# Normalised tokens through a top-half gated MLP, shared and routed experts

A Trainium2 kernel in raw Bass, and a series of changes to it. Each change is traced through the code, then its result is given.

The kernel walks four blocks of 512 tokens, and in each block a sequence of weight granules of 128 rows by up to 512 columns, held in a ring of six slots. In the first block every weight granule is split into a high and a low part by ScalarE and Pool and stored to DRAM by the sync queue; later blocks load the split parts back. TensorE forms nearly every product from three matmuls over the parts into eight PSUM banks, and ScalarE and VectorE read the banks out. VectorE and ScalarE together find, bit by bit, the threshold in `thr` that keeps the larger half of the gate values, and VectorE masks with it. Every engine runs its own program, so counted semaphores such as `bank_filled`, `bank_emptied`, `search`, `counted` and `lo_ready` carry all order between them.

## The inputs

The reference program's inputs, by name, type and shape:

~~~text
L0_attn_x: float32 [4, 512, 1024]
L0_attn_w_gate: float32 [2752, 1024]
L0_attn_w_up: float32 [2752, 1024]
L0_attn_w_down: float32 [1024, 2752]
L0_ffn_gate_w: float32 [1024, 8]
L0_ffn_up_w: float32 [1024, 2048]
L0_ffn_down_w: float32 [2048, 1024]
L0_ffn_fc1_w: float32 [1024, 512]
L0_ffn_fc2_w: float32 [512, 1024]
L0_ffn_expert_w: float32 [512, 512]
L0_ffn_ln_gamma: float32 [1024]
L0_ffn_ln_beta: float32 [1024]
~~~

## The kernel

This version passes the check below. Parts that the changes do not touch are left out, as marked.

~~~python
from contextlib import ExitStack
import numpy as np
import concourse.bass as bass
from concourse import mybir
F32 = mybir.dt.float32
F32R = mybir.dt.float32r
I32 = mybir.dt.int32
U8 = mybir.dt.uint8
BF16 = mybir.dt.bfloat16
I16 = mybir.dt.int16
ALU = mybir.AluOpType
ACT = mybir.ActivationFunctionType
AX = mybir.AxisListType
P = 128
N = 512
TOKENS, HID = 2048, 1024
GATED, SHARED, LATENT, EXPERTS = 2752, 2048, 512, 8
KEPT = GATED - GATED // 2
EPS = 1e-5
TILES = N // P
BLOCKS = TOKENS // N
HK = HID // P
LK = LATENT // P
GK = -(-GATED // P)
LAST = GATED - (GK - 1) * P
PAD = P - LAST
assert PAD == LAST
GC = -(-GATED // N)
TAIL = GATED - (GC - 1) * N
SC = SHARED // N
RING = 6
RAW = 4
LAG = 4
BITS = 31
STEPS = [(("gate", c), HK) for c in range(GC)]
# ... lines 36 to 40 left out
GROUPS = [GC - 2, GC - 1, *range(GC - 2)]
CHUNKS = [c for g in GROUPS for c in range(4 * g, min(4 * g + 4, GK))]
START, END, SET = {}, {}, {}
# ... lines 44 to 47 left out
GRANULES = _m
ENDS = sorted(END.values())
INNER = GRANULES - len(STEPS)
TURN_AFTER = [5, 9, 13, 17]
AHEAD = 4
TURN_LEAD = 5
FILLED, USE = {}, {}
USES = [0] * 8
def _fill(key, bank):
    FILLED[key] = len(FILLED)
    USE[key] = (bank, USES[bank])
    USES[bank] += 1
# ... lines 60 to 75 left out
FILLS = len(FILLED)
FIRST = [("token", 0), ("token", 1), ("weights", 0), ("token", 2), ("token", 3), ("weights", 1)]
# ... lines 78 to 81 left out
FIRST_FILLS = _m
FIRST_USES = [2, 2, 2, 2, 2, 2, 2, 2]
def filled(b, key):
    left_out = 2 * TILES if b == BLOCKS - 1 and key[:2] == ("out", 1) else 0
    return FIRST_FILLS + b * FILLS + FILLED[key] + 1 - left_out
def emptied(b, key):
    bank, use = USE[key]
    return bank, 1 + FIRST_USES[bank] + b * USES[bank] + use + 1
def released(b, m):
    return b * INNER + sum(1 for x in range(m + 1) if x not in ENDS)
UP0, OUT0, OUT1 = START[("up", 0)], START[("out", 0)], START[("out", 1)]
HIGH_FROM = {"latent": 0, "hidden": LK, "turn": LK + SC * TILES, "token": LK + SC * TILES + GK}
HIGHS = LK + SC * TILES + GK + 2 * TILES
def highs(b, kind, n):
    return 2 * TILES + b * HIGHS + HIGH_FROM[kind] + n
READ_AT = {END[name] + LAG: name for name, _ in STEPS if name[0] in ("gate", "latent", "routed", "shared")}
READ_UP_AT = {END[("up", g)] + (2 if g == GROUPS[-1] else LAG): ("up", g) for g in range(GC - 1)}
NV = TILES // 2
NS = TILES - NV
VECTOR_TILES, SCALAR_TILES = range(NV), range(NV, TILES)
SEARCH_AT = {END[("gate", GC - 1)] + LAG + 1: 0}
while len(SEARCH_AT) < BITS:
    _last = max(SEARCH_AT)
    SEARCH_AT[_last + 3] = len(SEARCH_AT)
SEARCH_FROM, SEARCH_END = min(SEARCH_AT), max(SEARCH_AT) + 3
MASK_AT = {max(SEARCH_END + 1 + i, END[("up", g)] + LAG + 1 if g < GC - 1 else 0): g
           for i, g in enumerate(GROUPS[:-1])}
MASK_AT[OUT0 + 3] = GROUPS[-1]
GATED_AT = {OUT0 - TURN_LEAD + c: c for c in range(GK)}
TURNED_AT = {OUT0 - TURN_LEAD + 3 + c: c for c in range(AHEAD)}
TURNED_AT.update({OUT0 + c: c for c in range(AHEAD, GK)})
assert len(GATED_AT) == GK and len(MASK_AT) == GC
READ_HIDDEN_AT = {END[("hidden", i)] + LAG: ("hidden", i) for i in range(SC)}
HIDDEN_AT = {END[("hidden", i)] + LAG + 1 + 2 * t: (i, t) for i in range(SC) for t in range(TILES)}
SQUARE_LAG = 2
BEHIND = RING - 1
GPSIMD_HI = list(range(SEARCH_FROM, OUT0))
NORM_AT = [OUT0 + 6 + 3 * t for t in range(TILES)]
TOKENS_AT = [OUT0 + 20, OUT0 + 21, OUT1 + 10, OUT1 + 14]
RESIDUAL_LOAD = [UP0 + 2, UP0 + 3, NORM_AT[0] + 3, NORM_AT[1] + 3]
TOKENS_LOAD = [OUT0 + 14, OUT0 + 15, OUT1 + 7, OUT1 + 11]
def scalar_his(m):
    return sum(1 for x in range(m + 1) if x not in GPSIMD_HI)
def granule_read(eng, granule_used, bank_filled, b, m):
    if m in ENDS:
        name = next(s for s in END if END[s] == m)
        eng.wait_ge(bank_filled, filled(b, (*name, TILES - 1)))
    else:
        eng.wait_ge(granule_used, released(b, m))
def slot_loads(b, m):
    g = b * GRANULES + m
    return 16 * len(range(GRANULES + (g - GRANULES) % RING, g + 1, RING))
MAG_STEPS = (GC - 1) + 4
def searched(k):
    return 1 + k * (3 + NV)
SEARCHES = searched(BITS) + TILES + 4
def program(nc, x, w_gate, w_up, w_down, up_w, down_w, fc1_w, expert_w, fc2_w, gamma, beta, routed_w, y):
    ctx = ExitStack()
    with ctx:
        def sb(name, shape, dt):
            return ctx.enter_context(nc.sbuf_tensor(name, shape, dt))
        def over(name, shape, dt, offset):
            return nc.alloc_sbuf_tensor_at(name, shape, dt, offset=offset)
        def sem(name):
            return ctx.enter_context(nc.semaphore(name))
        split_w = nc.dram_tensor("split_w", (GRANULES, P, 2, N), F32, kind="Internal").ap()
        size = GK * TILES * P * 4
# ... lines 149 to 166 left out
        tok = [sb(f"tok{i}", [P, HK, N], F32R) for i in range(2)]
        raw = sb("raw", [P, RAW, N], F32)
        w = sb("w", [P, RING, 2, N], F32R)
        positive = sb("positive", [P, GK, TILES, P], U8)
        gamma_all = sb("gamma_all", [P, HID], F32)
        beta_all = sb("beta_all", [P, HID], F32)
        ident = sb("ident", [P, P], F32)
        junk_v = sb("junk_v", [P, GK, P], BF16)
        junk_s = sb("junk_s", [P, GK, P], U8)
        thr = sb("thr", [P, TILES], F32)
        cand = sb("cand", [P, TILES], F32)
        cnt = sb("cnt", [P, TILES], F32)
        step = sb("step", [P, TILES], F32)
        taken = sb("taken", [P, TILES], I32)
        extra = sb("extra", [P, TILES], F32)
        most = sb("most", [P, 32], F32)
        most_t = sb("most_t", [P, 32], F32)
        ties = sb("ties", [P, 1], I32)
        neg = sb("neg", [P, TILES], F32)
        top = sb("top", [P, TILES, 8], F32)
        route = sb("route", [P, TILES], F32)
        stats = sb("stats", [P, TILES, 2, 6], F32)
        mv = sb("mv", [P, TILES, 2], F32)
        var = sb("var", [P, TILES], F32)
        std = sb("std", [P, TILES], F32)
        rstd = sb("rstd", [P, TILES], F32)
        banks = [ctx.enter_context(nc.psum_tensor(f"bank{i}", [P, N], F32)) for i in range(8)]
# ... lines 194 to 246 left out
        def split_slot_free(eng, m):
            eng.wait_ge(raw_loaded[m % RAW], 16 * (m // RAW + 1))
            if m >= RING:
                granule_read(eng, granule_used, bank_filled, 0, m - RING)
                eng.wait_ge(split_stored[m % RING], 16 * (m // RING))
        def rows_of(t):
            return rows[:, t % 2, :]
        block = ctx.enter_context(nc.Block())
        @block.sync
        def _(sp):
            def load_raw(m):
                src, width = source(m)
                if m == START[("routed", 0)]:
                    sp.wait_ge(routed_stored, 32)
                sp.dma_start(raw[:, m % RAW, 0:width], src).then_inc(raw_loaded[m % RAW], 16)
            def store_split(m):
                width = source(m)[1]
                sp.dma_start(split_w[m, :, :, 0:width],
                             w[:, m % RING, :, 0:width].bitcast(F32)).then_inc(split_stored[m % RING], 16)
            def load_split(g):
                m, r = g % GRANULES, g % RING
                width = source(m)[1]
                sp.dma_start(w[:, r, :, 0:width].bitcast(F32), split_w[m, :, :, 0:width]).then_inc(split_loaded[r], 16)
            def load_rows(b, t):
                sp.dma_start(rows_of(t), x[(b * TILES + t) * P:(b * TILES + t + 1) * P, :])\
                  .then_inc(rows_loaded[t % 2], 16)
            def store(b, i, t):
                s = slice(i * N, (i + 1) * N)
                bank, value = emptied(b, ("out", i, t))
                sp.wait_ge(bank_emptied[bank], value)
                sp.dma_start(y[(b * TILES + t) * P:(b * TILES + t + 1) * P, s], acc[:, t, s]).then_inc(stored, 16)
            for t in range(2):
                load_rows(0, t)
            for k in range(LK):
                sp.dma_start(expert_raw[:, k, :], expert_w[k * P:(k + 1) * P, :]).then_inc(first_loaded[k], 16)
                sp.dma_start(fc2_raw[:, k, :], fc2_w[k * P:(k + 1) * P, :]).then_inc(first_loaded[k], 16)
            for t in range(2, TILES):
                sp.wait_ge(bank_filled, FIRST_AT[("token", t - 2)] + 2)
                load_rows(0, t)
            for m in range(RAW):
                load_raw(m)
            sp.dma_start(gamma_all[:, :], gamma.to_broadcast([P, HID])).then_inc(consts_loaded, 16)
            sp.dma_start(beta_all[:, :], beta.to_broadcast([P, HID])).then_inc(consts_loaded, 16)
            for h in range(2):
                s = slice(h * N, (h + 1) * N)
                for t in range(LK):
                    sp.wait_ge(bank_emptied[4 + t], 2 + h)
                sp.dma_start(routed_w[:, s].rearrange("(k p) n -> p k n", p=P), acc[:, :, s]).then_inc(routed_stored, 16)
            for g in range(BLOCKS * GRANULES + BEHIND):
                if g < GRANULES:
                    sp.wait_ge(lo_ready, g + 1)
                    if g + RAW < GRANULES:
                        load_raw(g + RAW)
                    store_split(g)
                if g >= BEHIND and g - BEHIND + RING in range(GRANULES, BLOCKS * GRANULES):
                    b, m = divmod(g - BEHIND, GRANULES)
                    granule_read(sp, granule_used, bank_filled, b, m)
                    if b == 0:
                        sp.wait_ge(split_stored[m % RING], 16 * (m // RING + 1))
                    load_split(g - BEHIND + RING)
                if g - BEHIND in range(GRANULES - 1, BLOCKS * GRANULES, GRANULES):
                    for t in range(TILES):
                        store((g - BEHIND) // GRANULES, 1, t)
                if g not in range(GRANULES, GRANULES + BEHIND):
                    b, m = divmod(g if g < GRANULES else g - BEHIND, GRANULES)
                    for t in range(TILES):
                        if m == RESIDUAL_LOAD[t]:
                            if t < 2:
                                sp.wait_ge(bank_filled, filled(b, ("routed", 1, TILES - 1)))
                            else:
                                sp.wait_ge(apply_step, b * 4 * TILES + 4 * (t - 1))
                            load_rows(b, t)
                        if m == OUT1 + LAG + 2 + t:
                            store(b, 0, t)
                        if m == TOKENS_LOAD[t] and b + 1 < BLOCKS:
                            if t < 2:
                                sp.wait_ge(apply_step, b * 4 * TILES + 4 * (t + 3))
                            else:
                                sp.wait_ge(bank_filled, filled(b, ("token", t - 2, 1)))
                            load_rows(b + 1, t)
            sp.wait_ge(stored, 16 * (2 * TILES * BLOCKS + 1))
        @block.gpsimd
        def _(pool):
            pool.memset(ident[:, :], 0.0).then_inc(ident_ready, 1)
            pool.wait_ge(ident_ready, 1)
            pool.affine_select(out=ident[:, :], in_=ident[:, :], compare_op=ALU.not_equal, fill=1.0,
                               base=0, pattern=[[-1, P]], channel_multiplier=1).then_inc(ident_ready, 1)
            for h in range(2):
                for k in range(LK):
                    if h == 0:
                        pool.wait_ge(first_hi, 2 * k + 1)
                        pool.tensor_tensor(expert[1][:, k, :], expert_raw[:, k, :], expert[0][:, k, :],
                                           ALU.subtract).then_inc(first_lo, 1)
                        pool.wait_ge(first_hi, 2 * k + 2)
                    s = slice(h * N, (h + 1) * N)
                    pool.tensor_tensor(fc2[1][:, k, s], fc2_raw[:, k, s], fc2[0][:, k, s],
                                       ALU.subtract).then_inc(first_lo, 1)
            for b in range(BLOCKS):
                for m in range(GRANULES):
                    width = source(m)[1]
                    r = m % RING
                    words, hi, lo = raw[:, m % RAW, 0:width], w[:, r, 0, 0:width], w[:, r, 1, 0:width]
                    if b == 0:
                        if m in GPSIMD_HI:
                            split_slot_free(pool, m)
                            pool.tensor_scalar(hi, words, 1.0, 1.0, ALU.mult, ALU.mult).then_inc(gpsimd_hi, 1)
                            pool.wait_ge(gpsimd_hi, GPSIMD_HI.index(m) + 1)
                        else:
                            pool.wait_ge(hi_ready, scalar_his(m))
                        pool.tensor_tensor(lo, words, hi, ALU.subtract).then_inc(lo_ready, 1)
                    if m - SQUARE_LAG in HIDDEN_AT:
                        i, t = HIDDEN_AT[m - SQUARE_LAG]
                        pool.wait_ge(operand_hi, highs(b, "hidden", i * TILES + t + 1))
                        n = i % 2 * TILES + t
                        pool.tensor_tensor(squares[:, n, :], squares[:, n, :], squares[:, n, :],
                                           ALU.mult).then_inc(squared, 1)
                    if m in GATED_AT:
                        c = CHUNKS[GATED_AT[m]]
                        pool.wait_ge(masked, (b * GC + GROUPS.index(c // 4) + 1) * TILES)
                        if c == GK - 1:
                            pool.tensor_tensor(prod[:, c, :, LAST:P], prod[:, c, :, 0:LAST], mag[:, c, :, 0:LAST],
                                               ALU.mult).then_inc(doubled, 1)
                            pool.wait_ge(doubled, b + 1)
                        units = slice(0, P if c < GK - 1 else LAST)
                        pool.tensor_tensor(prod[:, c, :, units], prod[:, c, :, units], mag[:, c, :, units],
                                           ALU.mult).then_inc(prod_ready, 1)
        @block.scalar
        def _(act):
            def split(m):
                width = source(m)[1]
                r = m % RING
                split_slot_free(act, m)
                act.activation(w[:, r, 0, 0:width], raw[:, m % RAW, 0:width], ACT.Copy).then_inc(hi_ready, 1)
            def standard(e, t):
                act.wait_ge(norm_step, 5 * e + 5)
                act.activation(std[:, t:t + 1], var[:, t:t + 1], ACT.Sqrt).then_inc(std_ready, 1)
            def count(b, k, n, t):
                act.wait_ge(search, b * SEARCHES + searched(k) + 1)
                if k or n:
                    act.wait_ge(counted, (b * BITS + k) * NS + n)
                act.activation(junk_s[:, :, :], mag[:, :, t, :], ACT.Sign, scale=-1.0,
                               bias=cand[:, t:t + 1], accum_out=cnt[:, t:t + 1]).then_inc(counted, 1)
            def turn_tokens(t, fills):
                for h in range(2):
                    act.wait_ge(bank_filled, fills[h])
                    half = HK // 2
                    act.activation(tok[0][:, h * half:(h + 1) * half, t * P:(t + 1) * P],
                                   banks[2 * (t % 2) + h][:, :].rearrange("p (k n) -> p k n", n=P),
                                   ACT.Copy).then_inc(operand_hi, 1)
            def read_step(b, name):
                kind, i = name
                if kind == "routed" and i == 0:
                    act.wait_ge(stored, 16 * (b * 2 * TILES + 1))
                    act.wait_ge(route_ready, (b + 1) * (TILES + 1))
                for t in range(TILES):
                    bank = USE[(*name, t)][0]
                    if kind == "gate":
                        act.wait_ge(bank_filled, filled(b, (*name, t)))
                        if i < GC - 1:
                            act.activation(mag[:, 4 * i:4 * i + 4, t, :],
                                           banks[bank][:, :].rearrange("p (k n) -> p k n", n=P),
                                           ACT.Silu).then_inc(bank_emptied[bank], 1)
                        else:
                            act.activation(mag[:, GK - 2, t, :], banks[bank][:, 0:P], ACT.Silu).then_inc(silu_done, 1)
                            act.activation(mag[:, GK - 1, t, 0:LAST], banks[bank][:, P:P + LAST],
                                           ACT.Silu).then_inc(silu_done, 1)
                    if kind == "latent":
                        act.wait_ge(bank_filled, filled(b, (*name, t)))
                        act.activation(latent[0][:, t, :], banks[bank][:, :], ACT.Copy).then_inc(operand_hi, 1)
                    if kind == "hidden":
                        act.wait_ge(bank_filled, filled(b, (*name, t)))
                        act.activation(squares[:, i % 2 * TILES + t, :], banks[bank][:, :],
                                       ACT.Relu).then_inc(bank_emptied[bank], 1)
                    if kind == "routed":
                        act.wait_ge(bank_filled, filled(b, (*name, t)))
                        act.activation(acc[:, t, i * N:(i + 1) * N], banks[bank][:, :], ACT.Copy,
                                       scale=route[:, t:t + 1]).then_inc(bank_emptied[bank], 1)
            def square_hidden(b, i, t):
                bank, value = emptied(b, ("hidden", i, t))
                n = i % 2 * TILES + t
                act.wait_ge(bank_emptied[bank], value)
                act.activation(hidden[0][:, n, :], squares[:, n, :], ACT.Square).then_inc(operand_hi, 1)
            act.sem_inc(stored, 16)
            def first_parts(k):
                act.wait_ge(first_loaded[k], 32)
                act.activation(expert[0][:, k, :], expert_raw[:, k, :], ACT.Copy).then_inc(first_hi, 1)
                act.activation(fc2[0][:, k, :], fc2_raw[:, k, :], ACT.Copy).then_inc(first_hi, 1)
            def first_tokens(t):
                turn_tokens(t, [FIRST_AT[("token", t)] + 1, FIRST_AT[("token", t)] + 2])
# ... lines 436 to 447 left out
            for b in range(BLOCKS):
                for m in range(GRANULES):
# ... lines 450 to 466 left out
                    if m in TURNED_AT:
                        i = TURNED_AT[m]
                        c, bank = CHUNKS[i], USE[("turn", 0, i)][0]
                        act.wait_ge(bank_filled, filled(b, ("turn", 0, i)))
                        act.activation(prod_t[0][:, c, :], banks[bank][:, :], ACT.Copy).then_inc(operand_hi, 1)
        @block.tensor
        def _(pe):
            def product(out, left, right, first, last):
                pe.matmul(out, left[0], right[0], start=first, stop=False)
                pe.matmul(out, left[0], right[1], start=False, stop=False)
                return pe.matmul(out, left[1], right[0], start=False, stop=last)
            def wait_bank(b, key):
                bank, value = emptied(b, key)
                pe.wait_ge(bank_emptied[bank], value - 1)
            def turn_token(t):
                for h in range(2):
                    for k in range(HK // 2):
                        last = pe.transpose(banks[2 * (t % 2) + h][:, k * P:(k + 1) * P],
                                            rows_of(t)[:, (h * HK // 2 + k) * P:(h * HK // 2 + k + 1) * P], ident[:, :])
                    last.then_inc(bank_filled, 1)
            def turn_product(b, i):
                c, bank = CHUNKS[i], USE[("turn", 0, i)][0]
                wait_bank(b, ("turn", 0, i))
                pe.wait_ge(prod_ready, b * GK + i + 1)
                for t in range(TILES):
                    last = pe.transpose(banks[bank][:, t * P:(t + 1) * P], prod[:, c, t, :], ident[:, :])
                last.then_inc(bank_filled, 1)
            def granule(b, name, k, count):
                kind, i = name
# ... lines 496 to 498 left out
                if b == 0:
                    pe.wait_ge(lo_ready, m + 1)
                else:
                    pe.wait_ge(split_loaded[r], slot_loads(b, m))
# ... lines 503 to 514 left out
                for t in range(TILES):
# ... lines 516 to 533 left out
                    if k == count - 1:
                        last.then_inc(bank_filled, 1)
                if k < count - 1:
                    last.then_inc(granule_used, 1)
            for s in bank_emptied:
                pe.sem_inc(s, 1)
            pe.wait_ge(ident_ready, 2)
            for kind, i in FIRST:
# ... lines 542 to 547 left out
                else:
                    for k in range(LK):
                        pe.wait_ge(first_lo, 2 * LK + k + 1 if i else 2 * k + 2)
                        for t in range(LK):
                            if k == 0 and i:
# ... lines 553 to 555 left out
                            if k == LK - 1:
                                last.then_inc(bank_filled, 1)
            for b in range(BLOCKS):
                for name, count in STEPS:
# ... lines 560 to 572 left out
        def _(dve):
            def moments(e, t, src):
                dve.wait_ge(norm_step, 5 * e + 1)
                for h in range(2):
                    dve.bn_stats(stats[:, t, h, :], src[:, h * N:(h + 1) * N]).then_inc(norm_step, 1)
                dve.drain()
                dve.bn_aggr(mv[:, t, :], stats[:, t, :, :]).then_inc(norm_step, 1)
                dve.wait_ge(norm_step, 5 * e + 4)
                dve.tensor_scalar(var[:, t:t + 1], mv[:, t, 1:2], EPS, None, ALU.add).then_inc(norm_step, 1)
            def inverse(e, t):
                dve.wait_ge(std_ready, e + 1)
                dve.reciprocal(rstd[:, t:t + 1], std[:, t:t + 1]).then_inc(norm_step, 1)
                dve.wait_ge(norm_step, 5 * e + 6)
            def normalise(e, t, loads):
                dve.wait_ge(rows_loaded[t % 2], 16 * loads)
                moments(e, t, rows_of(t))
                inverse(e, t)
                dve.tensor_scalar(rows_of(t), rows_of(t), mv[:, t, 0:1], rstd[:, t:t + 1], ALU.subtract,
                                  ALU.mult).then_inc(tokens_ready, 1)
            def turn_tokens(t, highs):
                for h in range(2):
                    half = HK // 2
                    bank = 2 * (t % 2) + h
                    s = slice(t * P, (t + 1) * P)
                    dve.wait_ge(operand_hi, highs + h + 1)
                    dve.tensor_tensor(tok[1][:, h * half:(h + 1) * half, s],
                                      banks[bank][:, :].rearrange("p (k n) -> p k n", n=P),
                                      tok[0][:, h * half:(h + 1) * half, s], ALU.subtract).then_inc(bank_emptied[bank], 1)
            def read_gate(b, c):
# ... lines 602 to 609 left out
                for i, (ks, ns) in enumerate(parts):
                    dve.tensor_scalar(positive[:, ks, :, ns], mag[:, ks, :, ns], 0.0, 2.0, ALU.is_ge,
                                      ALU.mult).then_inc(signs_done, 1)
                    dve.wait_ge(signs_done, b * (GC + 1) + c + i + 1)
                    bits = mag[:, ks, :, ns].bitcast(I32)
                    dve.tensor_scalar(bits, bits, 0x7FFFFFFF, None, ALU.bitwise_and).then_inc(mag_ready, 1)
            def read_logits(b):
                for t in range(TILES):
                    bank = USE[("gate", GC - 1, t)][0]
                    dve.max(top[:, t, :], banks[bank][:, TAIL:TAIL + EXPERTS]).then_inc(route_ready, 1)
                dve.wait_ge(route_ready, b * (TILES + 1) + TILES)
                dve.tensor_tensor(route[:, :], top[:, :, 0], top[:, :, 1], ALU.add).then_inc(route_ready, 1)
            def read_step(b, name):
                kind, i = name
                if kind == "gate":
                    read_gate(b, i)
                    if i == GC - 1:
                        read_logits(b)
                        dve.memset(mag[:, GK - 1, :, LAST:P], -1.0).then_inc(mag_ready, 1)
                        dve.memset(prod[:, GK - 1, :, LAST:P], 0.0).then_inc(mag_ready, 1)
                        for t in range(TILES):
                            bank = USE[("gate", GC - 1, t)][0]
                            for ks, ns, first in ((GK - 2, slice(0, P), TAIL + EXPERTS),
                                                  (GK - 1, slice(0, LAST), TAIL + EXPERTS + P)):
                                ins = dve.scalar_tensor_tensor(
                                    out=prod[:, ks, t, ns], in0=positive[:, ks, t, ns], scalar=-1.0,
                                    in1=banks[bank][:, first:first + ns.stop], op0=ALU.add, op1=ALU.mult)
                                ins.then_inc(bank_emptied[bank] if ks == GK - 1 else kept, 1)
                for t in range(TILES):
                    key = (*name, t)
                    bank, value = USE[key][0], emptied(b, key)[1]
                    cols = slice(i % 2 * N, (i % 2 + 1) * N)
                    if kind == "latent":
                        dve.wait_ge(operand_hi, highs(b, kind, t + 1))
                        dve.tensor_tensor(latent[1][:, t, :], banks[bank][:, :], latent[0][:, t, :],
                                          ALU.subtract).then_inc(bank_emptied[bank], 1)
                    if kind == "shared":
                        dve.wait_ge(bank_filled, filled(b, key))
                        over_bank, over_value = emptied(b, ("routed" if i < 2 else "shared", i % 2, t))
                        dve.wait_ge(bank_emptied[over_bank], over_value)
                        dve.tensor_tensor(acc[:, t, cols], banks[bank][:, :], acc[:, t, cols],
                                          ALU.add).then_inc(bank_emptied[bank], 1)
                    if kind == "up":
                        dve.wait_ge(bank_filled, filled(b, key))
                        dve.scalar_tensor_tensor(out=prod[:, 4 * i:4 * i + 4, t, :],
                                                 in0=positive[:, 4 * i:4 * i + 4, t, :], scalar=-1.0,
                                                 in1=banks[bank][:, :].rearrange("p (k n) -> p k n", n=P),
                                                 op0=ALU.add, op1=ALU.mult).then_inc(bank_emptied[bank], 1)
            def settle(b, k):
                at = b * SEARCHES + searched(k) + 1 + NV
                dve.wait_ge(counted, (b * BITS + k + 1) * NS)
                dve.wait_ge(search, at)
                dve.scalar_tensor_tensor(out=step[:, :], in0=cnt[:, :], scalar=float(PAD + 1), in1=cand[:, :],
                                         op0=ALU.is_le, op1=ALU.mult).then_inc(search, 1)
                dve.wait_ge(search, at + 1)
                dve.tensor_tensor(thr[:, :], thr[:, :], step[:, :], ALU.max).then_inc(search, 1)
                dve.wait_ge(search, at + 2)
            def search_bit(b, k):
                at = b * SEARCHES + searched(k)
                dve.wait_ge(search, at)
                dve.tensor_scalar(cand[:, :].bitcast(I32), thr[:, :].bitcast(I32), 1 << (BITS - 1 - k), None,
                                  ALU.bitwise_or).then_inc(search, 1)
                for i, t in enumerate(VECTOR_TILES):
                    dve.wait_ge(search, at + 1 + i)
                    dve.tensor_scalar(junk_v[:, :, :], mag[:, :, t, :], cand[:, t:t + 1], float(1 - (GATED - KEPT)),
                                      ALU.is_lt, ALU.add, accum_out=cnt[:, t:t + 1]).then_inc(search, 1)
            def drop_ties(b):
                at = b * SEARCHES + searched(BITS)
                for t in range(TILES):
                    dve.wait_ge(search, at + t)
                    dve.tensor_scalar(junk_v[:, :, :], mag[:, :, t, :], thr[:, t:t + 1], None, ALU.is_ge, ALU.add,
                                      accum_out=cnt[:, t:t + 1]).then_inc(search, 1)
                dve.wait_ge(search, at + TILES)
                dve.tensor_scalar(extra[:, :], cnt[:, :], -float(KEPT), None, ALU.add).then_inc(search, 1)
                dve.wait_ge(search, at + TILES + 1)
                dve.tensor_reduce(most[:, 0:1], extra[:, :], AX.X, ALU.max).then_inc(search, 1)
                dve.wait_ge(search, at + TILES + 2)
                dve.transpose(most_t[:, :], most[:, :]).then_inc(search, 1)
                dve.wait_ge(search, at + TILES + 3)
                dve.tensor_reduce(ties[:, :], most_t[:, :], AX.X, ALU.max).then_inc(search, 1)
                dve.drain()
                excess = sum(dve.value_load(ties[q:q + 1, 0:1], min_val=0, max_val=GATED) for q in range(0, P, 32))
                with dve.If(excess > 0):
                    dve.scalar_tensor_tensor(out=cand[:, :], in0=thr[:, :], scalar=0.7 * 2.0 ** -23, in1=thr[:, :],
                                             op0=ALU.mult, op1=ALU.add)
                    for t in range(TILES):
                        dve.drain()
                        dve.tensor_scalar(junk_v[:, :, :], mag[:, :, t, :], cand[:, t:t + 1], None, ALU.is_ge,
                                          ALU.add, accum_out=cnt[:, t:t + 1])
                    dve.drain()
                    dve.tensor_scalar(taken[:, :], cnt[:, :], float(KEPT), None, ALU.is_ge)
                    dve.tensor_scalar(neg[:, :], cnt[:, :], -float(KEPT), None, ALU.add)
                    dve.drain()
                    dve.copy_predicated(thr[:, :], taken[:, :], cand[:, :])
                    dve.copy_predicated(extra[:, :], taken[:, :], neg[:, :])
                    dve.drain()
                    dve.tensor_scalar(neg[:, :], thr[:, :], -1.0, None, ALU.mult)
                    equal = junk_s[:, :, :].rearrange("p k n -> p (k n)")
                    rank = junk_v[:, :, :].bitcast(I16).rearrange("p k n -> p (k n)")
                    for t in range(TILES):
                        dve.drain()
                        dve.tensor_scalar(junk_s[:, :, :], mag[:, :, t, :], thr[:, t:t + 1], None, ALU.is_equal)
                        dve.drain()
                        dve.tensor_tensor_scan(rank, equal, equal, 0.0, ALU.add, ALU.max)
                        dve.drain()
                        dve.scalar_tensor_tensor(out=equal, in0=rank, scalar=extra[:, t:t + 1], in1=equal,
                                                 op0=ALU.is_le, op1=ALU.mult)
                        dve.drain()
                        dve.scalar_tensor_tensor(out=mag[:, :, t, :], in0=junk_s[:, :, :], scalar=neg[:, t:t + 1],
                                                 in1=mag[:, :, t, :], op0=ALU.mult, op1=ALU.add)
                    dve.drain()
            def mask(b, g):
                ks = slice(4 * g, min(4 * g + 4, GK))
                for t in range(TILES):
                    bank, value = emptied(b, ("up", g, t) if g < GC - 1 else ("gate", g, t))
                    dve.wait_ge(bank_emptied[bank], value)
                    if g == GC - 1:
                        dve.wait_ge(kept, (b + 1) * TILES)
                    dve.scalar_tensor_tensor(out=prod[:, ks, t, :], in0=mag[:, ks, t, :], scalar=thr[:, t:t + 1],
                                             in1=prod[:, ks, t, :], op0=ALU.is_ge, op1=ALU.mult)\
                       .then_inc(masked, 1)
            def add_out(b, i):
                for t in range(TILES):
                    bank = USE[("out", i, t)][0]
                    dve.wait_ge(bank_filled, filled(b, ("out", i, t)))
                    dve.wait_ge(apply_step, (b * TILES + t + 1) * 4)
                    dve.tensor_tensor(acc[:, t, i * N:(i + 1) * N], banks[bank][:, :], acc[:, t, i * N:(i + 1) * N],
                                      ALU.add).then_inc(bank_emptied[bank], 1)
            def apply_norm(b, t):
                at = (b * TILES + t) * 4
                dve.tensor_scalar(acc[:, t, :], acc[:, t, :], mv[:, t, 0:1], rstd[:, t:t + 1], ALU.subtract,
                                  ALU.mult).then_inc(apply_step, 1)
                dve.wait_ge(apply_step, at + 1)
                dve.tensor_tensor(acc[:, t, :], acc[:, t, :], gamma_all[:, :], ALU.mult).then_inc(apply_step, 1)
            def apply_rest(b, t):
                at = (b * TILES + t) * 4
                dve.wait_ge(apply_step, at + 2)
                dve.tensor_tensor(acc[:, t, :], acc[:, t, :], beta_all[:, :], ALU.add).then_inc(apply_step, 1)
                dve.wait_ge(apply_step, at + 3)
                dve.wait_ge(rows_loaded[t % 2], 16 * (2 + 4 * b + t // 2 + 1))
                dve.tensor_tensor(acc[:, t, :], acc[:, t, :], rows_of(t), ALU.add).then_inc(apply_step, 1)
            def first_copy(h):
                for t in range(LK):
                    dve.wait_ge(bank_filled, FIRST_AT[("weights", h)] + t + 1)
                    dve.tensor_copy(acc[:, t, h * N:(h + 1) * N], banks[4 + t][:, :]).then_inc(bank_emptied[4 + t], 1)
            dve.sem_inc(norm_step, 1)
# ... lines 756 to 761 left out
            turn_tokens(1, 2)
            normalise(2, 2, 2)
            normalise(3, 3, 2)
            first_copy(0)
            turn_tokens(2, 4)
            turn_tokens(3, 6)
            first_copy(1)
            dve.wait_ge(consts_loaded, 32)
            for b in range(BLOCKS):
                for m in range(GRANULES):
                    if m in READ_AT:
                        read_step(b, READ_AT[m])
                    if m - SQUARE_LAG - 1 in HIDDEN_AT:
                        i, t = HIDDEN_AT[m - SQUARE_LAG - 1]
                        n = i % 2 * TILES + t
                        dve.wait_ge(squared, b * SC * TILES + i * TILES + t + 1)
                        dve.tensor_tensor(hidden[1][:, n, :], squares[:, n, :], hidden[0][:, n, :],
                                          ALU.subtract).then_inc(hidden_lo, 1)
                    if m in READ_UP_AT:
                        read_step(b, READ_UP_AT[m])
                    if m == SEARCH_FROM:
                        dve.wait_ge(mag_ready, (b + 1) * MAG_STEPS)
                        dve.memset(thr[:, :], 0.0).then_inc(search, 1)
                    if m in SEARCH_AT:
                        if SEARCH_AT[m]:
                            settle(b, SEARCH_AT[m] - 1)
                        search_bit(b, SEARCH_AT[m])
                    if m == SEARCH_END:
                        settle(b, BITS - 1)
                        drop_ties(b)
                    if m in MASK_AT:
                        mask(b, MASK_AT[m])
                    for t in range(TILES):
                        if m == NORM_AT[t]:
                            for i in (2, 3):
# ... lines 797 to 818 left out
def kernel(**inputs):
# ... lines 820 to 833 left out
    args = [nc.dram_tensor(f"{k}_dram", v.shape, F32, kind="ExternalInput").ap() for k, v in arrays.items()]
    y = nc.dram_tensor("y_dram", (TOKENS, HID), F32, kind="ExternalOutput").ap()
    routed_w = nc.dram_tensor("routed_w", (LATENT, HID), F32, kind="Internal").ap()
# ... lines 837 to 840 left out
~~~

## The check

Each version is built for the chip and then run in the instruction-level simulator with its race detector on. The run must end, and the outputs must be finite and agree with the reference within bounds. A version can fail by a data race (a PSUM bank conflict among them), a semaphore race, a deadlock, NaN or inf, wrong values, a read of memory that it has not written, or a refusal by the build. The simulator fills memory that was never written with NaN and refuses most reads of bytes that still belong to an earlier tile.

## Change 1, to the kernel above

~~~diff
--- before.py
+++ after.py
@@ -133,7 +133,7 @@
     return 16 * len(range(GRANULES + (g - GRANULES) % RING, g + 1, RING))
 MAG_STEPS = (GC - 1) + 4
 def searched(k):
-    return 1 + k * (3 + NV)
+    return 1 + k * (2 + NV)
 SEARCHES = searched(BITS) + TILES + 4
 def program(nc, x, w_gate, w_up, w_down, up_w, down_w, fc1_w, expert_w, fc2_w, gamma, beta, routed_w, y):
     ctx = ExitStack()
@@ -176,7 +176,7 @@
         thr = sb("thr", [P, TILES], F32)
         cand = sb("cand", [P, TILES], F32)
         cnt = sb("cnt", [P, TILES], F32)
-        step = sb("step", [P, TILES], F32)
+        refused = sb("refused", [P, TILES], I32)
         taken = sb("taken", [P, TILES], I32)
         extra = sb("extra", [P, TILES], F32)
         most = sb("most", [P, 32], F32)
@@ -354,8 +354,8 @@
                         else:
                             pool.wait_ge(hi_ready, scalar_his(m))
                         pool.tensor_tensor(lo, words, hi, ALU.subtract).then_inc(lo_ready, 1)
-                    if m - SQUARE_LAG in HIDDEN_AT:
-                        i, t = HIDDEN_AT[m - SQUARE_LAG]
+                    if m in HIDDEN_AT:
+                        i, t = HIDDEN_AT[m]
                         pool.wait_ge(operand_hi, highs(b, "hidden", i * TILES + t + 1))
                         n = i % 2 * TILES + t
                         pool.tensor_tensor(squares[:, n, :], squares[:, n, :], squares[:, n, :],
@@ -381,7 +381,7 @@
                 act.wait_ge(norm_step, 5 * e + 5)
                 act.activation(std[:, t:t + 1], var[:, t:t + 1], ACT.Sqrt).then_inc(std_ready, 1)
             def count(b, k, n, t):
-                act.wait_ge(search, b * SEARCHES + searched(k) + 1)
+                act.wait_ge(search, b * SEARCHES + searched(k))
                 if k or n:
                     act.wait_ge(counted, (b * BITS + k) * NS + n)
                 act.activation(junk_s[:, :, :], mag[:, :, t, :], ACT.Sign, scale=-1.0,
@@ -656,21 +656,20 @@
                                                  in1=banks[bank][:, :].rearrange("p (k n) -> p k n", n=P),
                                                  op0=ALU.add, op1=ALU.mult).then_inc(bank_emptied[bank], 1)
             def settle(b, k):
-                at = b * SEARCHES + searched(k) + 1 + NV
+                at = b * SEARCHES + searched(k) + NV
+                bit = 1 << (BITS - 1 - k)
+                after = cand if k + 1 < BITS else thr
                 dve.wait_ge(counted, (b * BITS + k + 1) * NS)
                 dve.wait_ge(search, at)
-                dve.scalar_tensor_tensor(out=step[:, :], in0=cnt[:, :], scalar=float(PAD + 1), in1=cand[:, :],
-                                         op0=ALU.is_le, op1=ALU.mult).then_inc(search, 1)
+                dve.tensor_scalar(refused[:, :], cnt[:, :], float(PAD + 1), float(bit), ALU.is_gt,
+                                  ALU.mult).then_inc(search, 1)
                 dve.wait_ge(search, at + 1)
-                dve.tensor_tensor(thr[:, :], thr[:, :], step[:, :], ALU.max).then_inc(search, 1)
-                dve.wait_ge(search, at + 2)
+                dve.scalar_tensor_tensor(out=after[:, :].bitcast(I32), in0=cand[:, :].bitcast(I32), scalar=bit >> 1,
+                                         in1=refused[:, :], op0=ALU.bitwise_or, op1=ALU.bitwise_xor).then_inc(search, 1)
             def search_bit(b, k):
                 at = b * SEARCHES + searched(k)
-                dve.wait_ge(search, at)
-                dve.tensor_scalar(cand[:, :].bitcast(I32), thr[:, :].bitcast(I32), 1 << (BITS - 1 - k), None,
-                                  ALU.bitwise_or).then_inc(search, 1)
                 for i, t in enumerate(VECTOR_TILES):
-                    dve.wait_ge(search, at + 1 + i)
+                    dve.wait_ge(search, at + i)
                     dve.tensor_scalar(junk_v[:, :, :], mag[:, :, t, :], cand[:, t:t + 1], float(1 - (GATED - KEPT)),
                                       ALU.is_lt, ALU.add, accum_out=cnt[:, t:t + 1]).then_inc(search, 1)
             def drop_ties(b):
@@ -781,7 +780,7 @@
                         read_step(b, READ_UP_AT[m])
                     if m == SEARCH_FROM:
                         dve.wait_ge(mag_ready, (b + 1) * MAG_STEPS)
-                        dve.memset(thr[:, :], 0.0).then_inc(search, 1)
+                        dve.memset(cand[:, :].bitcast(I32), 1 << (BITS - 1)).then_inc(search, 1)
                     if m in SEARCH_AT:
                         if SEARCH_AT[m]:
                             settle(b, SEARCH_AT[m] - 1)
~~~

The change lets the threshold search carry its state in `cand`, with `refused` marking bits to clear, shortens the `search` count per bit, and moves Pool's squaring to the granules of `HIDDEN_AT`. Two things are to be checked: whether every wait on `search` matches the increments made and orders each access to `cand`, and whether Pool's earlier wait on `operand_hi` closes no cycle of waits.

`search` starts a block with one increment, from the `memset` of `cand`. Each bit adds `NV` = 2 in `search_bit` and 2 in `settle`, four in all, the stride `2 + NV`. After 31 bits it stands at 125, and `drop_ties` adds 8, so `SEARCHES` = 133 is exact. `count` and the first VectorE pass of bit k wait for `searched(k)`, the increment of the write that put `cand` in place. `settle` rewrites `cand` after `counted` covers both ScalarE reads and `search` both VectorE reads; the last bit writes `thr`, and `drop_ties` waits for 125. In `settle` the xor with `refused` clears a trial bit that failed and `bit >> 1` sets the next one, which gives the same `cand` as `thr` and the old `search_bit` gave.

Let h be a key of `HIDDEN_AT`, `END[("hidden", i)]` + 5 + 2t. Pool issues `lo` of granule h before it waits there. The awaited `ACT.Square` needs the `ACT.Relu`, hence PE's last granule of that step, at least five below h, whose `lo_ready` Pool has given. ScalarE's `split` leads back to Pool through `load_raw(g + RAW)`, which asks for a `lo` four granules lower. VectorE's wait on `squared` stays at h + 3. The chain ends in Pool work issued before the wait.

Verdict: it passes the check.

Result: the version passed the check.

## Change 2, on top of change 1

~~~diff
--- before.py
+++ after.py
@@ -354,8 +354,8 @@
                         else:
                             pool.wait_ge(hi_ready, scalar_his(m))
                         pool.tensor_tensor(lo, words, hi, ALU.subtract).then_inc(lo_ready, 1)
-                    if m in HIDDEN_AT:
-                        i, t = HIDDEN_AT[m]
+                    if m - SQUARE_LAG in HIDDEN_AT:
+                        i, t = HIDDEN_AT[m - SQUARE_LAG]
                         pool.wait_ge(operand_hi, highs(b, "hidden", i * TILES + t + 1))
                         n = i % 2 * TILES + t
                         pool.tensor_tensor(squares[:, n, :], squares[:, n, :], squares[:, n, :],
~~~

The change places Pool's in-place squaring of `squares` `SQUARE_LAG` granules after the `HIDDEN_AT` positions and leaves the rewritten search as it is. Two things are to be checked: whether Pool's waits on `operand_hi` and VectorE's on `squared` can all be met in the resulting program orders, and whether each slot of `squares` is refilled by `Relu` only after Pool and VectorE are done with it.

Let h be a key of `HIDDEN_AT`. Pool meets its wait on `operand_hi` at granule h + 2, after issuing `lo` for h + 1 and h + 2 in block 0. `square_hidden` waits for the `ACT.Relu`, whose step ended at least five granules below h. `STEPS` begins with the gate steps, so h lies past `SEARCH_FROM` and Pool's extra splits go through `split_slot_free`. Granule h + 2 needs raw words queued after `lo` of h - 2, and PE's use of granule h - 4. VectorE meets `squared` at h + 3, with the `READ_AT` reads of steps ending up to h - 1 already issued. The banks PE needs at h - 4 come from steps that ended below it, emptied by those reads or by ScalarE's, so both waits can be met.

A slot of `squares` is `i % 2 * TILES + t`, so the next `ACT.Relu` into it is that of hidden step i + 2, or of step i - 2 in the next block. Pool writes the slot in place and increments `squared`; VectorE waits for `b * SC * TILES + i * TILES + t + 1` before it reads. That subtraction remains the slot's last use as `squares`. Its place and its wait are untouched, so whatever orders the refill after it also covers Pool's earlier write.

Verdict: it passes the check.

Result: the version passed the check.

## Change 3, on top of change 2

~~~diff
--- before.py
+++ after.py
@@ -133,7 +133,7 @@
     return 16 * len(range(GRANULES + (g - GRANULES) % RING, g + 1, RING))
 MAG_STEPS = (GC - 1) + 4
 def searched(k):
-    return 1 + k * (2 + NV)
+    return 1 + k * (3 + NV)
 SEARCHES = searched(BITS) + TILES + 4
 def program(nc, x, w_gate, w_up, w_down, up_w, down_w, fc1_w, expert_w, fc2_w, gamma, beta, routed_w, y):
     ctx = ExitStack()
~~~

The change sets the stride in `searched(k)` to `3 + NV` per bit, which also changes `SEARCHES`, and leaves the search's instructions as they are. Two things are to be checked: whether `search_bit` and `settle` together increment `search` by that stride for each bit, and whether the values for which `count` and `drop_ties` wait are reached exactly when `cand` and `thr` are ready.

With `NV` = 2, `searched(0)` is 1 and `searched(1)` becomes 6. In block 0 the `memset` of `cand` brings `search` to 1. `search_bit` for bit 0 waits for 1 and 2 and adds two, giving 3. `settle` for bit 0 takes `at` = 1 + 2 = 3, waits for 3, writes `refused`, waits for 4, writes `cand`, and leaves `search` at 5. A bit therefore supplies four increments, while the stride asks for five.

VectorE goes on to `search_bit` for bit 1, whose first wait is for 6. The next increment of `search` would come from the pass behind that very wait, on the same in-order queue. ScalarE's `count` for bit 1 also waits for 6, so `counted` gains nothing either, and it would not raise `search`. `cand` for bit 1 is already complete at 5, yet both engines stand before it. VectorE then empties no further bank, PE stops on `bank_emptied`, and the splitting behind PE stops as well. `drop_ties`, waiting from `searched(31)` = 156 against 125 increments, is never reached.

Verdict: it deadlocks.

Result: the version deadlocked.

~~~text
DeadlockException: Deadlock detected!
simulate(): machine quiescent with 42 timeline(s) still parked — deadlock:
  core 0 I-17957: parked on SemWait { wait: SyncWait { sync_type: semaphore, id: 138, ant_name: Some("search"), wait_mode: sem_ge_imm, wait_value: Some(6), wait_reg: None }, receive_overhead_ns: 7 }
  core 0 I-17959: parked on DeviceAcquire { device: Engine { engine: DVE, component: WAIT_STAGE }, role: OTHER, parts: DeviceParts { mask: 65535, mode: 0 } }
  core 0 I-17961: parked on DeviceAcquire { device: Engine { engine: DVE, component: WAIT_STAGE }, role: OTHER, parts: DeviceParts { mask: 65535, mode: 0 } }
  core 0 I-2372: parked on SemWait { wait: SyncWait { sync_type: semaphore, id: 122, ant_name: Some("granule_used"), wait_mode: sem_ge_imm, wait_value: Some(57), wait_reg: None }, receive_overhead_ns: 8 }
[cut]
~~~
